# A change to a kernel

A Trainium2 kernel in Tile. Each change is traced through the code before it is run; then its result is given, and at the end why.

## The inputs

From the reference program:

~~~python
kernel_name = 'mk_conv_attn_hybrid_d2_conv_nchw96_f8f633'
~~~

The reference program's inputs, by name, type and shape:

~~~text
x: float32 [8, 96, 64, 64]
L0_conv_ln1_g: float32 [96]
L0_conv_ln1_b: float32 [96]
L0_conv_skip_scale: float32 [96]
L0_conv_ln2_g: float32 [96]
L0_conv_ln2_b: float32 [96]
L0_conv_skip_scale2: float32 [96]
L0_conv_in_proj_w: float32 [384, 96]
L0_conv_conv2d_w: float32 [192, 1, 3, 3]
L0_conv_conv2d_b: float32 [192]
L0_conv_x_proj_w: float32 [4, 38, 192]
L0_conv_dt_projs_w: float32 [4, 192, 6]
L0_conv_dt_projs_b: float32 [4, 192]
L0_conv_A_logs: float32 [768, 16]
L0_conv_Ds: float32 [768]
L0_conv_out_norm_g: float32 [192]
L0_conv_out_norm_b: float32 [192]
L0_conv_out_proj_w: float32 [96, 192]
L0_conv_cab_w1: float32 [32, 96, 3, 3]
L0_conv_cab_b1: float32 [32]
L0_conv_cab_w2: float32 [96, 32, 3, 3]
L0_conv_cab_b2: float32 [96]
L0_conv_ca_w1: float32 [3, 96, 1, 1]
L0_conv_ca_b1: float32 [3]
L0_conv_ca_w2: float32 [96, 3, 1, 1]
L0_conv_ca_b2: float32 [96]
L1_attn_Wqkv: float32 [96, 288]
L1_attn_bqkv: float32 [288]
L1_attn_Wff: float32 [96, 96]
L1_attn_bff: float32 [96]
L1_ffn_W1: float32 [384, 96]
L1_ffn_b1: float32 [384]
L1_ffn_W2: float32 [96, 384]
L1_ffn_b2: float32 [96]
~~~

## The kernel

This version passes the check below. Parts that the changes do not touch are left out, as marked.

~~~python
from contextlib import ExitStack
import numpy as np
import concourse.bass as bass
import concourse.tile as tile
from concourse import mybir
from concourse.masks import make_identity
F32 = mybir.dt.float32
F16 = mybir.dt.float16
BF16 = mybir.dt.bfloat16
F8 = mybir.dt.float8e5
AF = mybir.ActivationFunctionType
ALU = mybir.AluOpType
AX = mybir.AxisListType
PSUM = bass.MemoryType.PSUM
DRAM = bass.MemoryType.DRAM
B, C, H, W = 8, 96, 64, 64
L = H * W
NP = B // 2
DI = 192
NS = 16
K = 4
R = 6
G = 32
CH = 1024
NCH = L // CH
EPS = 1e-5
PR = 76
HD = 16
HID = 384
LN1G, LN1B, SKIP, LN2G, LN2B, SKIP2, CABB2, CAB2, BFF, B2 = range(10)
def phase_a(tc, a, xi_d, zs_d, inp_d, xd_d):
    nc = tc.nc
    with ExitStack() as ctx:
        cp = ctx.enter_context(tc.tile_pool(name="a_const", bufs=1))
        xp = ctx.enter_context(tc.tile_pool(name="a_x", bufs=2))
        sp = ctx.enter_context(tc.tile_pool(name="a_small", bufs=2))
        op = ctx.enter_context(tc.tile_pool(name="a_out", bufs=2))
        bp = ctx.enter_context(tc.tile_pool(name="a_big", bufs=1))
        ps = ctx.enter_context(tc.tile_pool(name="a_ps", bufs=6, space=PSUM))
        pst = ctx.enter_context(tc.tile_pool(name="a_pst", bufs=1, space=PSUM))
        ident = cp.tile([128, 128], F32, name="ident")
        make_identity(nc, ident)
        mean128 = cp.tile([128, 128], F32, name="mean128")
        nc.vector.memset(mean128, 1.0 / 128)
        vec = cp.tile([C, 10], F32, name="vec")
        nc.sync.dma_start(vec, a["vec96"])
        eps = cp.tile([128, 1], F32, name="eps")
        nc.vector.memset(eps, EPS)
        convb = cp.tile([128, 2], F32, name="convb")
        nc.sync.dma_start(convb, a["convb"])
        xwa = cp.tile([128, 2, PR], F32, name="xwa")
        nc.sync.dma_start(xwa, a["xwa"])
        xwb = cp.tile([64, 2, PR], F32, name="xwb")
        nc.sync.dma_start(xwb, a["xwb"])
        win = cp.tile([C, 2 * DI], F32, name="win")
        nc.sync.dma_start(win, a["winT"])
        wmain = cp.tile([C, 9, 128], F32, name="wmain")
        wmix = cp.tile([C, 9, 128], F32, name="wmix")
        nc.vector.memset(wmix, 0.0)
        with tc.tile_pool(name="a_cw", bufs=2) as cw:
            for t in range(9):
                tap = cw.tile([C, DI], F32, name="tap")
# ... lines 63 to 69 left out
        for i in range(2):
            pad = cp.tile([C, H + 2, W + 2], F32, name=f"pad{i}")
            nc.gpsimd.memset(pad, 0.0)
            pads.append(pad)
        for b in range(B):
            p, half = divmod(b, 2)
            xt = xp.tile([128, G, C], F32, name="xt")
            nc.sync.dma_start(xt, a["x"][b].rearrange("(g p c) -> p g c", p=128, c=C))
            st = sp.tile([128, G, 6], F32, name="st")
            tmv = sp.tile([128, G, 2], F32, name="tmv")
# ... lines 80 to 84 left out
            gps = pst.tile([128, 2, G], F32, name="gps")
            nc.tensor.matmul(gps[:, 0, :], mean128, tm, start=True, stop=True)
            gm = sp.tile([128, G], F32, name="gm")
            nc.vector.tensor_copy(gm, gps[:, 0, :])
            q = sp.tile([128, G], F32, name="q")
# ... lines 90 to 93 left out
            r = sp.tile([128, G], F32, name="r")
            nc.scalar.activation(r, gps[:, 1, :], AF.Sqrt, bias=eps)
            nc.vector.reciprocal(r, r)
            s = sp.tile([128, G], F32, name="s")
# ... lines 98 to 101 left out
            nc.vector.tensor_mul(s, s, r)
            def wide(v):
                return v.unsqueeze(2).to_broadcast([128, G, C])
            xn = xp.tile([128, G, C], F32, name="xn")
# ... lines 106 to 110 left out
            for j in range(8):
                tp = ps.tile([128, 512], F32, name="ps")
# ... lines 113 to 123 left out
                ti = ps.tile([128, 512], F32, name="ps")
# ... lines 125 to 128 left out
                if j % 4 == 0:
                    inp = op.tile([C, 2048], F32, name="inp")
# ... lines 131 to 134 left out
            xis = bp.tile([128, L], F32, name="xis")
            mix = bp.tile([128, L], F32, name="mix")
            xiw = bp.tile([128, L], F32, name="xiw")
            mixw = bp.tile([64, L], F32, name="mixw")
            def flipped(t, at):
                return t.rearrange("p (w h) -> p h w", h=H)[:, at.start // W : at.stop // W, :]
            for j in range(8):
                if j % 4 == 0:
                    zss = op.tile([128, 2048], F32, name="zss")
                at = slice(j * 512, j * 512 + 512)
                for w, dst, bias in ((wmain, xis, 0), (wmix, mix, 1)):
                    pc = ps.tile([128, 512], F32, name="ps")
                    for t in range(9):
                        dy, dx = divmod(t, 3)
                        nc.tensor.matmul(
                            pc.rearrange("p (h w) -> p h w", w=W),
                            w[:, t, :],
# ... lines 152 to 154 left out
                        )
                    nc.scalar.activation(dst[:, at], pc, AF.Silu, bias=convb[:, bias : bias + 1])
                pz = ps.tile([128, 512], F32, name="ps")
                nc.tensor.matmul(
                    pz.rearrange("p (h w) -> p h w", w=W),
                    win[:, DI : DI + 128],
                    pad[:, 8 * j + 1 : 8 * j + 9, 1 : W + 1],
                    start=True,
                    stop=True,
                )
                nc.scalar.activation(zss[:, (j % 4) * 512 : (j % 4) * 512 + 512], pz, AF.Silu)
                if j % 4 == 3:
                    cols = slice((j - 3) * 512, (j + 1) * 512)
                    nc.gpsimd.tensor_copy(
                        flipped(xiw, cols), xis[:, cols].rearrange("p (h w) -> p h w", w=W)
                    )
                    nc.gpsimd.tensor_copy(
                        flipped(mixw, cols), mix[0:64, cols].rearrange("p (h w) -> p h w", w=W)
                    )
                    nc.sync.dma_start(xi_d[0][p][half][:, cols], xis[:, cols])
                    nc.sync.dma_start(xi_d[0][p][2][rows, cols], mix[0:64, cols])
                    nc.sync.dma_start(zs_d[p][half][:, cols], zss)
                    nc.sync.dma_start(zs_d[p][2][rows, cols], mix[64:128, cols])
            nc.sync.dma_start(xi_d[1][p][half], xiw)
            nc.sync.dma_start(xi_d[1][p][2][rows, :], mixw)
            for o, main, rest in ((0, xis, mix), (1, xiw, mixw)):
                for j in range(8):
                    if j % 2 == 0:
                        xd = op.tile([PR, 1024], F32, name="xd")
                    at = slice(j * 512, j * 512 + 512)
                    px = ps.tile([128, 512], F32, name="ps")
                    nc.tensor.matmul(px[0:PR, :], xwa[:, o, :], main[:, at], start=True, stop=False)
                    nc.tensor.matmul(
                        px[0:PR, :], xwb[:, o, :], rest[0:64, at], start=False, stop=True
                    )
                    nc.vector.tensor_copy(xd[:, (j % 2) * 512 : (j % 2) * 512 + 512], px[0:PR, :])
                    if j % 2 == 1:
                        nc.sync.dma_start(xd_d[o][b][:, (j - 1) * 512 : (j + 1) * 512], xd)
def phase_s(tc, a, xi_d, xd_d, dl_d, du_d):
    nc = tc.nc
    with ExitStack() as ctx:
        cp = ctx.enter_context(tc.tile_pool(name="s_const", bufs=1))
        wp = ctx.enter_context(tc.tile_pool(name="s_w", bufs=3))
        ps = ctx.enter_context(tc.tile_pool(name="s_ps", bufs=4, space=PSUM))
        dtw = cp.tile([2 * R, K, 3, 128], F32, name="dtw")
        nc.sync.dma_start(dtw, a["dtw"])
        dtb = cp.tile([128, K, 3], F32, name="dtb")
        nc.sync.dma_start(dtb, a["dtb"])
        for p in range(NP):
            for o in range(2):
                for c in range(NCH):
                    at = slice(c * CH, c * CH + CH)
                    xs = []
                    for T in range(3):
                        t = wp.tile([128, CH], F32, name=f"xs{T}")
                        nc.sync.dma_start(t, xi_d[o][p][T][:, at])
                        xs.append(t)
                    for i in range(2):
                        k = o + 2 * i
                        st = wp.tile([2 * R, CH], F32, name="st")
                        r0 = 64 + R * i
                        for b in range(2):
                            nc.sync.dma_start(
                                st[R * b : R * b + R, :], xd_d[o][2 * p + b][r0 : r0 + R, at]
                            )
                        for T in range(3):
                            pd = ps.tile([128, CH], F32, name="ps")
                            for h in range(CH // 512):
                                hs = slice(h * 512, h * 512 + 512)
                                nc.tensor.matmul(
                                    pd[:, hs], dtw[:, k, T, :], st[:, hs], start=True, stop=True
                                )
                            dl = wp.tile([128, CH], F32, name="dl")
                            nc.scalar.activation(
                                dl, pd, AF.Softplus, bias=dtb[:, k, T : T + 1]
                            )
                            nc.sync.dma_start(dl_d[k][p][T][:, at], dl)
                            du = wp.tile([128, CH], F32, name="du")
                            nc.vector.tensor_mul(du, dl, xs[T])
                            part = wp.tile([128, 3, CH], BF16, name="part")
                            nc.scalar.copy(part[:, 0, :], du)
                            nc.vector.tensor_sub(du, du, part[:, 0, :])
                            nc.scalar.copy(part[:, 1, :], du)
                            nc.gpsimd.tensor_sub(part[:, 2, :], du, part[:, 1, :])
                            for s in range(3):
                                nc.sync.dma_start(
                                    du_d[k][p][T][:, 32 * s : 32 * s + 32, at], part[:, s, :]
                                )
class InOrder:
    def __init__(self, tc):
        self.tc, self.last = tc, None
    def matmul(self, *args, **kw):
        traced = self.tc.nc.cur_bb.bb.instructions
        n = len(traced)
        self.tc.nc.tensor.matmul(*args, **kw)
        for i in traced[n:]:
            if i.engine == mybir.EngineType.PE:
                if self.last is not None:
                    self.tc.add_manual_dep(
                        i,
                        self.last.name,
                        mybir.DependencyInfo(
                            mybir.DependencyClass.NoSync, mybir.DependencyReason.DATA
                        ),
                        reason="order",
                    )
                self.last = i
def phase_b(tc, a, xi_d, xd_d, dl_d, du_d, y_d):
    nc = tc.nc
    with ExitStack() as ctx:
        cp = ctx.enter_context(tc.tile_pool(name="b_const", bufs=1))
        bcp = ctx.enter_context(tc.tile_pool(name="b_bc", bufs=4))
        sp = ctx.enter_context(tc.tile_pool(name="b_s", bufs=8))
        wp = ctx.enter_context(tc.tile_pool(name="b_w", bufs=3))
        hcp = ctx.enter_context(tc.tile_pool(name="b_hc", bufs=8))
        ps = ctx.enter_context(tc.tile_pool(name="b_ps", bufs=3, space=PSUM))
        psy = ctx.enter_context(tc.tile_pool(name="b_psy", bufs=1, space=PSUM))
        sel = cp.tile([96, 4, 128], BF16, name="sel")
        with tc.tile_pool(name="b_tmp", bufs=1) as tp:
            self32 = tp.tile([96, 4, 128], F32, name="self32")
            nc.sync.dma_start(self32, a["sel"])
            nc.vector.tensor_copy(sel, self32)
        add = cp.tile([128, 4, 32], F32, name="add")
        nc.sync.dma_start(add, a["add"])
        am = cp.tile([128, K * 3 * 16], F32, name="am")
        nc.sync.dma_start(am, a["alog"])
        nc.scalar.activation(am, am, AF.Exp)
        nc.vector.tensor_scalar_mul(am, am, -1.0)
        dsk = cp.tile([128, K, 3], F32, name="dsk")
        nc.sync.dma_start(dsk, a["ds"])
        dsum = cp.tile([128, 3], F32, name="dsum")
        nc.vector.tensor_add(dsum, dsk[:, 0, :], dsk[:, 1, :])
        nc.vector.tensor_add(dsum, dsum, dsk[:, 2, :])
        nc.vector.tensor_add(dsum, dsum, dsk[:, 3, :])
        ys = [cp.tile([128, L], F32, name=f"y{T}") for T in range(3)]
        pe = InOrder(tc)
        halves = [slice(h * 512, h * 512 + 512) for h in range(CH // 512)]
        jobs = [
            (p, k, ci, T) for p in range(NP) for k in (1, 3, 0, 2)
            for ci in range(NCH) for T in range(3)
        ]
        units = [(job, q, j) for job in range(len(jobs)) for q in range(4) for j in range(4)]
        chunk, carries, bcs, S, pbs, hcs, yps = {}, {}, {}, {}, {}, {}, {}
        def where(job):
            p, k, ci, T = jobs[job]
            c = NCH - 1 - ci if k >= 2 else ci
            return p, k, ci, c, T, slice(c * CH, c * CH + CH)
        def load(job):
            p, k, ci, c, T, at = where(job)
            if T == 0:
                if ci == 0:
                    carries[p, k] = wp.tile([128, 3, 16], F32, name="carry", bufs=2)
                for b in range(2):
                    t = bcp.tile([128, 2, CH], F32, name="bc")
                    for i in range(2):
                        r0 = 32 * (k // 2) + 16 * i
                        nc.sync.dma_start(
                            t[:, i, :],
                            xd_d[k % 2][2 * p + b][r0 : r0 + 16, at]
                            .unsqueeze(1)
                            .to_broadcast([16, 8, CH]),
                        )
                    bcs[job // 3, b] = t
            for j in range(4):
                S[job, j] = sp.tile([96, CH], BF16, name="S")
                nc.sync.dma_start(S[job, j], du_d[k][p][T][j, :, at])
        def spread(u):
            job, q, j = units[u]
            if q == 0 and j == 0:
                load(job)
            pbs[u] = ps.tile([128, CH], F32, name="pb")
            for hs in halves:
                pe.matmul(pbs[u][:, hs], sel[:, q, :], S[job, j][:, hs], start=True, stop=True)
        def scan(u):
            job, q, j = units[u]
            p, k, ci, c, T, at = where(job)
            g = 4 * j + q
            step, last = (-1, 0) if k >= 2 else (1, CH - 1)
            m = bcs[job // 3, j // 2 if T == 2 else T]
            carry = carries[p, k][:, T, g : g + 1]
            dl = wp.tile([128, CH], F32, name="dl", bufs=4)
            nc.sync.dma_start(
                dl,
                dl_d[k][p][T][8 * g : 8 * g + 8, at].unsqueeze(0).to_broadcast([16, 8, CH]),
            )
            ai = (k * 3 + T) * 16 + g
            da = wp.tile([128, CH], F32, name="da")
            nc.scalar.activation(da, dl, AF.Exp, scale=am[:, ai : ai + 1])
            pb = pbs.pop(u)
            nc.vector.tensor_mul(pb, pb, m[:, 0, :])
            hh = wp.tile([128, CH], F32, name="hh")
            nc.vector.tensor_tensor_scan(
                hh[:, ::step], da[:, ::step], pb[:, ::step],
                0.0 if ci == 0 else carry, ALU.mult, ALU.add,
            )
            if ci < NCH - 1:
                nc.scalar.copy(carry, hh[:, last : last + 1])
            hc = hcp.tile([128, CH], F32, name="hc")
            nc.gpsimd.tensor_mul(hc, hh, m[:, 1, :])
            hcs[u] = hc
        def total(u):
            job, q, j = units[u]
            if q == 0:
                yps[job] = psy.tile([128, CH], F32, name="yp")
            for hs in halves:
                for i in range(4):
                    pe.matmul(
                        yps[job][32 * i : 32 * i + 32, hs], add[:, q, :],
                        hcs[u - 3 + i][:, hs],
                        start=(q == 0), stop=(q == 3),
                    )
            for i in range(4):
                hcs.pop(u - 3 + i)
            if q == 3:
                merge(job)
        def merge(job):
            p, k, ci, c, T, at = where(job)
            y, yp = ys[T], yps.pop(job)
            if k % 2:
                m = CH // H
                yv = y.rearrange("p (h w) -> p w h", w=W)[:, c * m : c * m + m, :]
                pv = yp.rearrange("p (w h) -> p w h", h=H)
                if k == 1:
                    nc.vector.tensor_copy(yv, pv)
                else:
                    nc.vector.tensor_add(yv, pv, yv)
                return
            if k == 0:
                xs = wp.tile([128, CH], F32, name="xs", bufs=2)
                nc.sync.dma_start(xs, xi_d[0][p][T][:, at])
                nc.vector.scalar_tensor_tensor(
                    y[:, at], xs, dsum[:, T : T + 1], y[:, at], ALU.mult, ALU.add
                )
            nc.vector.tensor_add(y[:, at], yp, y[:, at])
            if k == 2:
                nc.sync.dma_start(y_d[p][T][:, at], y[:, at])
        ahead = 3
        for u in range(ahead):
            spread(u)
        for u in range(len(units)):
            scan(u)
            if u + ahead < len(units):
                spread(u + ahead)
            if u % 4 == 0 and u > 0:
                total(u - 1)
        total(len(units) - 1)
def phase_c(tc, a, y_d, zs_d, inp_d, x1_d):
    nc = tc.nc
    with ExitStack() as ctx:
        cp = ctx.enter_context(tc.tile_pool(name="c_const", bufs=1))
        lp = ctx.enter_context(tc.tile_pool(name="c_load", bufs=3))
        wp = ctx.enter_context(tc.tile_pool(name="c_work", bufs=3))
        ps = ctx.enter_context(tc.tile_pool(name="c_ps", bufs=4, space=PSUM))
        lo, hi, whole = slice(0, 64), slice(64, 128), slice(0, 128)
        def ones(name, *blocks):
            t = cp.tile([128, 128], F32, name=name)
            nc.vector.memset(t, 0.0)
            for rows, columns in blocks:
                nc.vector.memset(t[rows, columns], 1.0)
            return t
        full = ones("full", (whole, whole))
        adds = {
# ... lines 417 to 424 left out
        eps = cp.tile([128, 1], F32, name="eps")
        nc.vector.memset(eps, EPS)
        vec = cp.tile([C, 10], F32, name="vec")
        nc.sync.dma_start(vec, a["vec96"])
        on = cp.tile([128, 2, 3], F32, name="on")
        nc.sync.dma_start(on, a["on"])
        wo = cp.tile([128, 3, C], F32, name="wo")
        nc.sync.dma_start(wo, a["woT"])
        for p in range(NP):
            for j in range(NCH):
                sl = slice(j * CH, j * CH + CH)
                yt, zt = [], []
                for T in range(3):
                    t = lp.tile([128, CH], F32, name=f"yt{T}")
                    nc.sync.dma_start(t, y_d[p][T][:, sl])
                    yt.append(t)
                    t = lp.tile([128, CH], F32, name=f"zt{T}")
                    nc.sync.dma_start(t, zs_d[p][T][:, sl])
                    zt.append(t)
                def sums(v, T):
                    t = ps.tile([128, CH], F32, name="ps")
                    for h in range(CH // 512):
                        hs = slice(h * 512, h * 512 + 512)
                        src = [q for q in range(3) if (T, q) in adds]
                        for q in src:
                            nc.tensor.matmul(
                                t[:, hs],
                                adds[T, q],
                                v[q][:, hs],
                                start=(q == src[0]),
                                stop=(q == src[-1]),
                            )
                    return t
                for T, t in enumerate([sums(yt, T) for T in range(3)]):
                    nc.vector.scalar_tensor_tensor(
# ... lines 460 to 462 left out
                for T in range(3):
                    t = wp.tile([128, CH], F32, name=f"sq{T}", bufs=2)
                    nc.scalar.activation(t, yt[T], AF.Square)
                    sq.append(t)
                for T in range(3):
                    v = sums(sq, T)
                    rs = wp.tile([128, CH], F32, name="rs")
# ... lines 470 to 480 left out
                for b in range(2):
                    inp = lp.tile([C, CH], F32, name="inp")
                    nc.sync.dma_start(inp, inp_d[2 * p + b][:, sl])
                    po = ps.tile([128, CH], F32, name="ps")
# ... lines 485 to 496 left out
def phase_d(tc, a, x1_d, out):
    nc = tc.nc
    with ExitStack() as ctx:
        cp = ctx.enter_context(tc.tile_pool(name="d_const", bufs=1))
        bp = ctx.enter_context(tc.tile_pool(name="d_big", bufs=2))
        b1p = ctx.enter_context(tc.tile_pool(name="d_big1", bufs=1))
        wp = ctx.enter_context(tc.tile_pool(name="d_work", bufs=2))
        ps = ctx.enter_context(tc.tile_pool(name="d_ps", bufs=3, space=PSUM))
        ps1 = ctx.enter_context(tc.tile_pool(name="d_ps1", bufs=1, space=PSUM))
        def load(name, shape):
            t = cp.tile(shape, F32, name=f"c_{name}")
            nc.sync.dma_start(t, a[name])
            return t
        ones = cp.tile([C, C], F32, name="ones")
        nc.vector.memset(ones, 1.0)
        eps = cp.tile([C, 1], F32, name="eps")
# ... lines 513 to 522 left out
        w1q = cp.tile([C, HID], F8, name="w1q")
        w2q = cp.tile([128, 3, C], F8, name="w2q")
        b1q = cp.tile([128, 3], F8, name="b1q")
        b2q = cp.tile([C, 1], F8, name="b2q")
        b1f = cp.tile([128, 3], F32, name="b1f")
        b2f = cp.tile([C, 1], F32, name="b2f")
# ... lines 529 to 537 left out
        for i in range(2):
            t = cp.tile([C, H + 2, W + 2], F32, name=f"pad{i}")
            nc.gpsimd.memset(t, 0.0)
            pads.append(t)
            t = cp.tile([96, H + 2, W + 2], F32, name=f"gpad{i}")
            nc.gpsimd.memset(t, 0.0)
            gpads.append(t)
        def halves():
            return [slice(h * 512, h * 512 + 512) for h in range(CH // 512)]
        def normalized(v):
            t = ps.tile([128, CH], F32, name="ps")
            for hs in halves():
                nc.tensor.matmul(t[0:C, hs], ones, v[:, hs], start=True, stop=True)
            xc = wp.tile([C, CH], F32, name="xc")
            nc.vector.scalar_tensor_tensor(xc, t[0:C, :], -1.0 / C, v, ALU.mult, ALU.add)
            sq = wp.tile([C, CH], F32, name="sq")
            nc.scalar.activation(sq, xc, AF.Square)
            t = ps.tile([128, CH], F32, name="ps")
            for hs in halves():
                nc.tensor.matmul(t[0:C, hs], ones, sq[:, hs], start=True, stop=True)
            rs = wp.tile([C, CH], F32, name="rs")
# ... lines 559 to 561 left out
        for b in range(B):
            pad, gpad = pads[b % 2], gpads[b % 2]
            x1 = bp.tile([C, L], F32, name="x1")
# ... lines 565 to 576 left out
            def conv(w, src, taps, j):
                t = ps.tile([128, CH], F32, name="ps")
# ... lines 579 to 599 left out
            cb = b1p.tile([C, L], F32, name="cb")
            part = wp.tile([C, NCH], F32, name="part")
# ... lines 602 to 608 left out
            pooled = wp.tile([C, 1], F32, name="pooled")
            nc.vector.tensor_reduce(pooled, part, AX.X, ALU.add)
            pa = ps1.tile([128, 2], F32, name="pa")
            nc.tensor.matmul(pa[0:3, 0:1], ca1, pooled, start=True, stop=True)
            s1 = wp.tile([3, 1], F32, name="s1")
            nc.scalar.activation(s1, pa[0:3, 0:1], AF.Relu, bias=cab1, scale=1.0 / L)
            nc.tensor.matmul(pa[0:C, 1:2], ca2, s1, start=True, stop=True)
            s2 = wp.tile([C, 1], F32, name="s2")
            nc.scalar.activation(s2, pa[0:C, 1:2], AF.Sigmoid, bias=vec[:, CAB2 : CAB2 + 1])
            tn = b1p.tile([C + 1, L], F32, name="tn")
            nc.vector.memset(tn[C : C + 1, :], 1.0)
            vk = ps1.tile([128, C], F32, name="vk")
            for j in range(NCH):
                at = slice(j * CH, j * CH + CH)
                xin = wp.tile([C, CH], F32, name="xin")
# ... lines 624 to 631 left out
                for i in range(CH // 256):
                    pk = ps.tile([128, 2, 512], F32, name="ps")
                    kv = wp.tile([128, 2, 2 * C], F32, name="kv")
# ... lines 635 to 650 left out
            vkm = wp.tile([C, C], F32, name="vkm")
            nc.vector.tensor_mul(vkm, vk[0:C, :], hmask)
            pm = ps1.tile([128, C], F32, name="vk")
            nc.tensor.matmul(pm[0:C, :], vkm, wff, start=True, stop=True)
            mm = wp.tile([C, C], F32, name="mm")
            nc.vector.tensor_copy(mm, pm[0:C, :])
            for j in range(NCH):
                at = slice(j * CH, j * CH + CH)
                pq = ps.tile([128, CH], F32, name="ps")
                for h, hs in enumerate(halves()):
                    t0 = j * CH + h * 512
                    nc.tensor.matmul(
                        pq[0:C, hs], wqkv[:, 0:C], tn[:, t0 : t0 + 512], start=True, stop=True
                    )
                qt = wp.tile([C, CH], F32, name="qt")
                nc.scalar.copy(qt, pq[0:C, :])
                pt = ps.tile([128, CH], F32, name="ps")
                for hs in halves():
                    nc.tensor.matmul(pt[0:C, hs], mm, qt[:, hs], start=True, stop=True)
                t1 = x1[:, at]
                nc.vector.scalar_tensor_tensor(
                    t1, pt[0:C, :], vec[:, BFF : BFF + 1], t1, ALU.add, ALU.add
                )
                xc, rs = normalized(t1)
                x8 = wp.tile([C, CH], F8, name="x8")
                nc.vector.tensor_tensor(x8, xc, rs, ALU.mult, saturate=False)
                h8 = wp.tile([128, 3, CH], F8, name="h8")
                for i in range(3):
                    ph = ps.tile([128, CH], F32, name="ps")
                    for hs in halves():
                        nc.tensor.matmul(
                            ph[:, hs], w1q[:, i * 128 : i * 128 + 128], x8[:, hs],
                            start=True, stop=True,
                        )
                    h16 = wp.tile([128, CH], F16, name="h16")
                    nc.scalar.copy(h16, ph)
                    nc.vector.tensor_scalar(
                        h16, h16, b1f[:, i : i + 1], 0.0, ALU.add, ALU.max
                    )
                    nc.vector.tensor_copy(h8[:, i, :], h16, saturate=False)
                po = ps.tile([128, CH], F32, name="ps")
                for hs in halves():
                    for i in range(3):
                        nc.tensor.matmul(
                            po[0:C, hs], w2q[:, i, :], h8[:, i, hs],
                            start=(i == 0), stop=(i == 2),
                        )
                o16 = wp.tile([C, CH], F16, name="o16")
                nc.scalar.copy(o16, po[0:C, :])
                nc.vector.tensor_scalar(o16, o16, b2f, None, ALU.add)
                nc.gpsimd.tensor_add(t1, t1, o16)
            nc.sync.dma_start(out[b], x1)
def block(tc, a, out):
    with tc.tile_pool(name="dram", bufs=1, space=DRAM) as dp:
        def pairs(name):
            return [
                [dp.tile([128, L], F32, name=f"{name}{p}_{T}") for T in range(3)]
                for p in range(NP)
            ]
        zs_d, y_d = pairs("zs"), pairs("y")
        xi_d = [pairs(f"xi{o}") for o in range(2)]
        dl_d = [pairs(f"dl{k}") for k in range(K)]
        du_d = [
            [
                [dp.tile([4, 96, L], BF16, name=f"du{k}_{p}_{T}") for T in range(3)]
                for p in range(NP)
            ]
            for k in range(K)
        ]
        xd_d = [[dp.tile([PR, L], F32, name=f"xd{o}_{b}") for b in range(B)] for o in range(2)]
        inp_d = [dp.tile([C, L], F32, name=f"inp{b}") for b in range(B)]
        x1_d = [dp.tile([C, L], F32, name=f"x1_{b}") for b in range(B)]
        phase_a(tc, a, xi_d, zs_d, inp_d, xd_d)
        phase_s(tc, a, xi_d, xd_d, dl_d, du_d)
        phase_b(tc, a, xi_d, xd_d, dl_d, du_d, y_d)
        phase_c(tc, a, y_d, zs_d, inp_d, x1_d)
        phase_d(tc, a, x1_d, out)
def layouts(i):
    i = {n: np.asarray(v) for n, v in i.items()}
    l0 = {n[8:]: v for n, v in i.items() if n.startswith("L0_conv_")}
    f = np.float32
    def tiles(v):
        m = np.concatenate([v[..., 128:], v[..., 128:]], -1)
        return np.moveaxis(np.stack([v[..., :128], v[..., :128], m], -1), -2, 0)
    xpw = l0["x_proj_w"]
    xw = np.zeros((DI, 2, PR), f)
    dtw = np.zeros((2 * R, K, 3, 128), f)
    parts = (
        (0, slice(0, 128), 0, slice(0, 128)),
        (1, slice(0, 128), 1, slice(0, 128)),
        (2, slice(0, 64), 0, slice(128, 192)),
        (2, slice(64, 128), 1, slice(128, 192)),
    )
    for k in range(K):
        i0, o = divmod(k, 2)
        xw[:, o, 32 * i0 : 32 * i0 + 32] = xpw[k, R:].T
        xw[:, o, 64 + R * i0 : 64 + R * i0 + R] = xpw[k, :R].T
        for T, rows, b, ch in parts:
            dtw[R * b : R * b + R, k, T, rows] = l0["dt_projs_w"][k, ch, :].T
    sel = np.zeros((3, 4, 8, 4, NS, 8), f)
    add = np.zeros((NS, 8, 4, 4, 8), f)
    for q in range(4):
        for d in range(8):
            sel[:, q, d, q, :, d] = 1
            add[:, d, q, q, d] = 1
    alog = tiles(np.moveaxis(l0["A_logs"].reshape(K, DI, NS), 2, 1))
    alog = alog.reshape(16, 8, K, NS, 3).transpose(3, 1, 2, 4, 0)
# ... lines 758 to 771 left out
    out = {
# ... lines 773 to 778 left out
        "xwb": xw[128:],
        "dtw": dtw,
        "sel": sel.reshape(96, 4, 128),
        "add": add.reshape(128, 4, 32),
        "dtb": tiles(l0["dt_projs_b"]),
        "alog": alog.reshape(128, -1),
        "ds": tiles(l0["Ds"].reshape(K, DI)),
        "on": tiles(np.stack([l0["out_norm_g"], l0["out_norm_b"]])),
        "woT": woT,
        "cabw1": np.tile(l0["cab_w1"].transpose(1, 2, 3, 0).reshape(C, 9, 32), (1, 1, 3)),
        "cabw2": l0["cab_w2"].transpose(2, 1, 3, 0).reshape(96, 3, C),
        "cabb1": np.tile(l0["cab_b1"].reshape(32, 1), (3, 1)),
# ... lines 791 to 801 left out
def kernel(**inputs):
# ... lines 803 to 806 left out
    for name, v in layouts(inputs).items():
        arrays[f"in_{name}"] = v
        args[name] = nc.dram_tensor(
            f"in_{name}", v.shape, mybir.dt.from_np(v.dtype), kind="ExternalInput"
        ).ap()
    out = nc.dram_tensor("out", (B, C, L), F32, kind="ExternalOutput").ap()
# ... lines 813 to 817 left out
~~~

## The check

Each version is built for the chip and then run in the instruction-level simulator with its race detector on. The run must end, and the outputs must be finite and agree with the reference within bounds. A version can fail by a data race, a semaphore race, a deadlock, NaN or inf, wrong values, a read of memory that it has not written, or a refusal by the build. The simulator fills memory that was never written with NaN and refuses most reads of bytes that still belong to an earlier tile. Tile gives a tile its slot at its first write; tiles of one tag take their slots in the order in which the code first writes them, while other ready work may be reordered; a deadlock over slots is found when the kernel is built.

## Change 1, to the kernel above

~~~diff
--- before.py
+++ after.py
@@ -190,56 +190,6 @@
                     nc.vector.tensor_copy(xd[:, (j % 2) * 512 : (j % 2) * 512 + 512], px[0:PR, :])
                     if j % 2 == 1:
                         nc.sync.dma_start(xd_d[o][b][:, (j - 1) * 512 : (j + 1) * 512], xd)
-def phase_s(tc, a, xi_d, xd_d, dl_d, du_d):
-    nc = tc.nc
-    with ExitStack() as ctx:
-        cp = ctx.enter_context(tc.tile_pool(name="s_const", bufs=1))
-        wp = ctx.enter_context(tc.tile_pool(name="s_w", bufs=3))
-        ps = ctx.enter_context(tc.tile_pool(name="s_ps", bufs=4, space=PSUM))
-        dtw = cp.tile([2 * R, K, 3, 128], F32, name="dtw")
-        nc.sync.dma_start(dtw, a["dtw"])
-        dtb = cp.tile([128, K, 3], F32, name="dtb")
-        nc.sync.dma_start(dtb, a["dtb"])
-        for p in range(NP):
-            for o in range(2):
-                for c in range(NCH):
-                    at = slice(c * CH, c * CH + CH)
-                    xs = []
-                    for T in range(3):
-                        t = wp.tile([128, CH], F32, name=f"xs{T}")
-                        nc.sync.dma_start(t, xi_d[o][p][T][:, at])
-                        xs.append(t)
-                    for i in range(2):
-                        k = o + 2 * i
-                        st = wp.tile([2 * R, CH], F32, name="st")
-                        r0 = 64 + R * i
-                        for b in range(2):
-                            nc.sync.dma_start(
-                                st[R * b : R * b + R, :], xd_d[o][2 * p + b][r0 : r0 + R, at]
-                            )
-                        for T in range(3):
-                            pd = ps.tile([128, CH], F32, name="ps")
-                            for h in range(CH // 512):
-                                hs = slice(h * 512, h * 512 + 512)
-                                nc.tensor.matmul(
-                                    pd[:, hs], dtw[:, k, T, :], st[:, hs], start=True, stop=True
-                                )
-                            dl = wp.tile([128, CH], F32, name="dl")
-                            nc.scalar.activation(
-                                dl, pd, AF.Softplus, bias=dtb[:, k, T : T + 1]
-                            )
-                            nc.sync.dma_start(dl_d[k][p][T][:, at], dl)
-                            du = wp.tile([128, CH], F32, name="du")
-                            nc.vector.tensor_mul(du, dl, xs[T])
-                            part = wp.tile([128, 3, CH], BF16, name="part")
-                            nc.scalar.copy(part[:, 0, :], du)
-                            nc.vector.tensor_sub(du, du, part[:, 0, :])
-                            nc.scalar.copy(part[:, 1, :], du)
-                            nc.gpsimd.tensor_sub(part[:, 2, :], du, part[:, 1, :])
-                            for s in range(3):
-                                nc.sync.dma_start(
-                                    du_d[k][p][T][:, 32 * s : 32 * s + 32, at], part[:, s, :]
-                                )
 class InOrder:
     def __init__(self, tc):
         self.tc, self.last = tc, None
@@ -259,16 +209,19 @@
                         reason="order",
                     )
                 self.last = i
-def phase_b(tc, a, xi_d, xd_d, dl_d, du_d, y_d):
+def phase_b(tc, a, xi_d, xd_d, dl_d, du_d, ya_d, ys_d, y_d):
     nc = tc.nc
     with ExitStack() as ctx:
         cp = ctx.enter_context(tc.tile_pool(name="b_const", bufs=1))
         bcp = ctx.enter_context(tc.tile_pool(name="b_bc", bufs=4))
-        sp = ctx.enter_context(tc.tile_pool(name="b_s", bufs=8))
+        sp = ctx.enter_context(tc.tile_pool(name="b_s", bufs=4))
         wp = ctx.enter_context(tc.tile_pool(name="b_w", bufs=3))
         hcp = ctx.enter_context(tc.tile_pool(name="b_hc", bufs=8))
+        yp_ = ctx.enter_context(tc.tile_pool(name="b_y", bufs=3))
+        gp = ctx.enter_context(tc.tile_pool(name="b_bg", bufs=2))
         ps = ctx.enter_context(tc.tile_pool(name="b_ps", bufs=3, space=PSUM))
         psy = ctx.enter_context(tc.tile_pool(name="b_psy", bufs=1, space=PSUM))
+        psg = ctx.enter_context(tc.tile_pool(name="b_psg", bufs=1, space=PSUM))
         sel = cp.tile([96, 4, 128], BF16, name="sel")
         with tc.tile_pool(name="b_tmp", bufs=1) as tp:
             self32 = tp.tile([96, 4, 128], F32, name="self32")
@@ -286,22 +239,86 @@
         nc.vector.tensor_add(dsum, dsk[:, 0, :], dsk[:, 1, :])
         nc.vector.tensor_add(dsum, dsum, dsk[:, 2, :])
         nc.vector.tensor_add(dsum, dsum, dsk[:, 3, :])
-        ys = [cp.tile([128, L], F32, name=f"y{T}") for T in range(3)]
+        dtw = cp.tile([2 * R, K, 3, 128], F32, name="dtw")
+        nc.sync.dma_start(dtw, a["dtw"])
+        dtb = cp.tile([128, K, 3], F32, name="dtb")
+        nc.sync.dma_start(dtb, a["dtb"])
+        yps = psy.tile([128, 2, 256], F32, name="yp")
         pe = InOrder(tc)
         halves = [slice(h * 512, h * 512 + 512) for h in range(CH // 512)]
         jobs = [
             (p, k, ci, T) for p in range(NP) for k in (1, 3, 0, 2)
             for ci in range(NCH) for T in range(3)
         ]
-        units = [(job, q, j) for job in range(len(jobs)) for q in range(4) for j in range(4)]
-        chunk, carries, bcs, S, pbs, hcs, yps = {}, {}, {}, {}, {}, {}, {}
+        units = [(job, j, q) for job in range(len(jobs)) for j in range(4) for q in range(4)]
+        carries, bcs, S, dls, sts, pbs, hcs = {}, {}, {}, {}, {}, {}, {}
         def where(job):
             p, k, ci, T = jobs[job]
             c = NCH - 1 - ci if k >= 2 else ci
             return p, k, ci, c, T, slice(c * CH, c * CH + CH)
-        def load(job):
+        def steps(job):
             p, k, ci, c, T, at = where(job)
             if T == 0:
+                sts[job // 3] = gp.tile([2 * R, CH], F32, name="st", bufs=1)
+                r0 = 64 + R * (k // 2)
+                for b in range(2):
+                    nc.sync.dma_start(
+                        sts[job // 3][R * b : R * b + R, :],
+                        xd_d[k % 2][2 * p + b][r0 : r0 + R, at],
+                    )
+            xs = gp.tile([128, CH], F32, name="xs")
+            nc.sync.dma_start(xs, xi_d[k % 2][p][T][:, at])
+            yield
+            dl = gp.tile([128, CH], F32, name="dls")
+            for hs in halves:
+                pd = psg.tile([128, 512], F32, name="pg")
+                pe.matmul(
+                    pd, dtw[:, k, T, :], sts[job // 3][:, hs], start=True, stop=True
+                )
+                nc.scalar.activation(dl[:, hs], pd, AF.Softplus, bias=dtb[:, k, T : T + 1])
+                yield
+            du = gp.tile([128, CH], F32, name="du", bufs=1)
+            nc.gpsimd.tensor_mul(du, dl, xs)
+            nc.sync.dma_start(dl_d[k][p][T][:, at], dl)
+            yield
+            part = gp.tile([128, 3, CH], BF16, name="part", bufs=1)
+            nc.scalar.copy(part[:, 0, :], du)
+            yield
+            nc.gpsimd.tensor_sub(du, du, part[:, 0, :])
+            yield
+            nc.scalar.copy(part[:, 1, :], du)
+            yield
+            nc.gpsimd.tensor_sub(part[:, 2, :], du, part[:, 1, :])
+            yield
+            for s in range(3):
+                nc.sync.dma_start(du_d[k][p][T][:, 32 * s : 32 * s + 32, at], part[:, s, :])
+            yield
+        def join(p):
+            for T in range(3):
+                yc = gp.tile([128, L], F32, name="yc", bufs=1)
+                nc.sync.dma_start(yc, ys_d[1][p][T])
+                ycv = yc.rearrange("p (w h) -> p h w", h=H)
+                for c in range(NCH):
+                    at = slice(c * CH, c * CH + CH)
+                    rows = slice(c * CH // W, (c + 1) * CH // W)
+                    xs = gp.tile([128, CH], F32, name="jx")
+                    nc.sync.dma_start(xs, xi_d[0][p][T][:, at])
+                    yr = gp.tile([128, CH], F32, name="jy")
+                    nc.sync.dma_start(yr, ys_d[0][p][T][:, at])
+                    yield
+                    nc.scalar.mul(xs, xs, dsum[:, T : T + 1])
+                    yield
+                    nc.gpsimd.tensor_add(yr, yr, xs)
+                    yield
+                    yv = yr.rearrange("p (h w) -> p h w", w=W)
+                    nc.gpsimd.tensor_add(yv, yv, ycv[:, rows, :])
+                    yield
+                    nc.sync.dma_start(y_d[p][T][:, at], yr)
+                    yield
+        def fetch(u):
+            job, j, q = units[u]
+            p, k, ci, c, T, at = where(job)
+            if j == 0 and q == 0 and T == 0:
                 if ci == 0:
                     carries[p, k] = wp.tile([128, 3, 16], F32, name="carry", bufs=2)
                 for b in range(2):
@@ -315,33 +332,34 @@
                             .to_broadcast([16, 8, CH]),
                         )
                     bcs[job // 3, b] = t
-            for j in range(4):
+            if q == 0:
                 S[job, j] = sp.tile([96, CH], BF16, name="S")
                 nc.sync.dma_start(S[job, j], du_d[k][p][T][j, :, at])
+            g = 4 * j + q
+            dls[u] = wp.tile([128, CH], F32, name="dl", bufs=5)
+            nc.sync.dma_start(
+                dls[u],
+                dl_d[k][p][T][8 * g : 8 * g + 8, at].unsqueeze(0).to_broadcast([16, 8, CH]),
+            )
+        def weight(u):
+            job, j, q = units[u]
+            return bcs[job // 3, j // 2 if job % 3 == 2 else job % 3]
         def spread(u):
-            job, q, j = units[u]
-            if q == 0 and j == 0:
-                load(job)
+            job, j, q = units[u]
             pbs[u] = ps.tile([128, CH], F32, name="pb")
             for hs in halves:
                 pe.matmul(pbs[u][:, hs], sel[:, q, :], S[job, j][:, hs], start=True, stop=True)
         def scan(u):
-            job, q, j = units[u]
+            job, j, q = units[u]
             p, k, ci, c, T, at = where(job)
             g = 4 * j + q
             step, last = (-1, 0) if k >= 2 else (1, CH - 1)
-            m = bcs[job // 3, j // 2 if T == 2 else T]
             carry = carries[p, k][:, T, g : g + 1]
-            dl = wp.tile([128, CH], F32, name="dl", bufs=4)
-            nc.sync.dma_start(
-                dl,
-                dl_d[k][p][T][8 * g : 8 * g + 8, at].unsqueeze(0).to_broadcast([16, 8, CH]),
-            )
             ai = (k * 3 + T) * 16 + g
             da = wp.tile([128, CH], F32, name="da")
-            nc.scalar.activation(da, dl, AF.Exp, scale=am[:, ai : ai + 1])
+            nc.scalar.activation(da, dls.pop(u), AF.Exp, scale=am[:, ai : ai + 1])
             pb = pbs.pop(u)
-            nc.vector.tensor_mul(pb, pb, m[:, 0, :])
+            nc.vector.tensor_mul(pb, pb, weight(u)[:, 0, :])
             hh = wp.tile([128, CH], F32, name="hh")
             nc.vector.tensor_tensor_scan(
                 hh[:, ::step], da[:, ::step], pb[:, ::step],
@@ -350,54 +368,80 @@
             if ci < NCH - 1:
                 nc.scalar.copy(carry, hh[:, last : last + 1])
             hc = hcp.tile([128, CH], F32, name="hc")
-            nc.gpsimd.tensor_mul(hc, hh, m[:, 1, :])
+            nc.gpsimd.tensor_mul(hc, hh, weight(u)[:, 1, :])
             hcs[u] = hc
         def total(u):
-            job, q, j = units[u]
-            if q == 0:
-                yps[job] = psy.tile([128, CH], F32, name="yp")
-            for hs in halves:
+            job, j, q = units[u]
+            p, k, ci, c, T, at = where(job)
+            yp = yps[:, j % 2, :]
+            for n in range(4):
                 for i in range(4):
                     pe.matmul(
-                        yps[job][32 * i : 32 * i + 32, hs], add[:, q, :],
-                        hcs[u - 3 + i][:, hs],
-                        start=(q == 0), stop=(q == 3),
-                    )
+                        yp[32 * i : 32 * i + 32, :], add[:, n, :],
+                        hcs[u - 3 + n][:, 256 * i : 256 * i + 256],
+                        start=(n == 0), stop=(n == 3),
+                    )
+            for n in range(4):
+                hcs.pop(u - 3 + n)
+            y = yp_.tile([128, 256], F32, name="y")
+            o = k % 2
+            if k < 2:
+                nc.scalar.copy(y, yp)
+                nc.sync.dma_start(ya_d[o][p][T][c, j], y)
+                return
+            prev = yp_.tile([128, 256], F32, name="prev")
+            nc.sync.dma_start(prev, ya_d[o][p][T][c, j])
+            nc.vector.tensor_add(y, yp, prev)
             for i in range(4):
-                hcs.pop(u - 3 + i)
-            if q == 3:
-                merge(job)
-        def merge(job):
-            p, k, ci, c, T, at = where(job)
-            y, yp = ys[T], yps.pop(job)
-            if k % 2:
-                m = CH // H
-                yv = y.rearrange("p (h w) -> p w h", w=W)[:, c * m : c * m + m, :]
-                pv = yp.rearrange("p (w h) -> p w h", h=H)
-                if k == 1:
-                    nc.vector.tensor_copy(yv, pv)
-                else:
-                    nc.vector.tensor_add(yv, pv, yv)
-                return
-            if k == 0:
-                xs = wp.tile([128, CH], F32, name="xs", bufs=2)
-                nc.sync.dma_start(xs, xi_d[0][p][T][:, at])
-                nc.vector.scalar_tensor_tensor(
-                    y[:, at], xs, dsum[:, T : T + 1], y[:, at], ALU.mult, ALU.add
+                nc.sync.dma_start(
+                    ys_d[o][p][T][
+                        32 * j : 32 * j + 32, c * CH + 256 * i : c * CH + 256 * i + 256
+                    ],
+                    y[32 * i : 32 * i + 32, :],
                 )
-            nc.vector.tensor_add(y[:, at], yp, y[:, at])
-            if k == 2:
-                nc.sync.dma_start(y_d[p][T][:, at], y[:, at])
-        ahead = 3
+        def beside():
+            for job in range(2, len(jobs)):
+                yield job - 1, steps(job)
+                p, k, ci, T = jobs[job]
+                if p > 0 and k == 1 and ci == 1 and T == 0:
+                    yield len(jobs), join(p - 1)
+        todo = [g for g in beside()]
+        for job in range(2):
+            for _ in steps(job):
+                pass
+        ahead, early = 3, 4
+        def finish(before):
+            for g in [g for g in todo if g[0] < before]:
+                for _ in g[1]:
+                    pass
+                todo.remove(g)
+        for u in range(early):
+            fetch(u)
         for u in range(ahead):
             spread(u)
         for u in range(len(units)):
+            if u + early < len(units):
+                if (u + early) % 16 == 0:
+                    finish((u + early) // 16)
+                fetch(u + early)
             scan(u)
             if u + ahead < len(units):
                 spread(u + ahead)
             if u % 4 == 0 and u > 0:
                 total(u - 1)
+            else:
+                while todo:
+                    for g in todo:
+                        if g[0] <= u // 16 + 1 or g[0] == len(jobs):
+                            break
+                    else:
+                        break
+                    if next(g[1], g) is not g:
+                        break
+                    todo.remove(g)
         total(len(units) - 1)
+        for _ in join(NP - 1):
+            pass
 def phase_c(tc, a, y_d, zs_d, inp_d, x1_d):
     nc = tc.nc
     with ExitStack() as ctx:
@@ -708,6 +752,14 @@
                 for p in range(NP)
             ]
         zs_d, y_d = pairs("zs"), pairs("y")
+        ys_d = [pairs(f"ys{o}") for o in range(2)]
+        ya_d = [
+            [
+                [dp.tile([NCH, 4, 128, 256], F32, name=f"ya{o}_{p}_{T}") for T in range(3)]
+                for p in range(NP)
+            ]
+            for o in range(2)
+        ]
         xi_d = [pairs(f"xi{o}") for o in range(2)]
         dl_d = [pairs(f"dl{k}") for k in range(K)]
         du_d = [
@@ -721,8 +773,7 @@
         inp_d = [dp.tile([C, L], F32, name=f"inp{b}") for b in range(B)]
         x1_d = [dp.tile([C, L], F32, name=f"x1_{b}") for b in range(B)]
         phase_a(tc, a, xi_d, zs_d, inp_d, xd_d)
-        phase_s(tc, a, xi_d, xd_d, dl_d, du_d)
-        phase_b(tc, a, xi_d, xd_d, dl_d, du_d, y_d)
+        phase_b(tc, a, xi_d, xd_d, dl_d, du_d, ya_d, ys_d, y_d)
         phase_c(tc, a, y_d, zs_d, inp_d, x1_d)
         phase_d(tc, a, x1_d, out)
 def layouts(i):
~~~

### Trace

1. The hunks in order.
 - `phase_s` goes. With it go its three-deep `s_w` slots, its `s_ps` PSUM tiles, and the phase order "all `dl_d`/`du_d`, then scan".
 - Pools: `b_s` drops from 8 to 4 buffers. New are `b_y` (3), `b_bg` (2) and `b_psg` (1 PSUM). The resident `ys` tiles leave; `dtw`, `dtb` and one fixed tile `yps` `[128, 2, 256]` arrive. Units become `(job, j, q)`.
 - `load` gives way to `fetch(u)` (reads `bc`, `S`, `dl`); new are `steps(job)` (generator, fills `dl_d`/`du_d`) and `join(p)` (generator, `ys_d` to `y_d`).
 - `scan` takes `dls.pop(u)` and `weight(u)`.
 - `total` writes half banks of `yps`, then `ya_d` (k < 2) or `ys_d` (k >= 2). `merge` goes.
 - `beside`, `todo`, `finish` and a new main loop interleave the generators.
 - `block` makes the DRAM tiles `ys_d` and `ya_d` and drops the call of `phase_s`.

2. PSUM room. `pb` is 4 KiB, two banks, times 3 gives 6. `yp` is 2*256*4 = 2048 bytes, one bank. `pg` is one bank. The total is 8, which fits the eight banks of the Trainium skill's PSUM page.

3. SBUF room. Constants are about 9 KiB; `bc` 32, `S` 8, `da` 12, `hh` 12, `dl` 20, `hc` 32, `y` and `prev` 6. `b_bg` holds `st` 4, `xs` 8, `dls` 8, `du` 4, `part` 6, `yc` 16, `jx` 8, `jy` 8, which is 62. The sum is about 195 KiB with the small temporary, against about 208 usable. It fits with more than 5 KiB spare.

4. Do the half-bank groups in `total` destroy each other? For u = 3, j = 0, the matmuls run n = 0..3, and i = 0..3 picks partitions `32*i`. Each i is its own quadrant, and `start=(n == 0)` opens each quadrant once before its n = 1..3 additions. For u = 7, j = 1 the start clears the bits of the bank's quadrants, but the j = 0 group has already had `stop` and only its data is still read. By the PSUM page only bits are cleared, not data. PE queue order is kept by `InOrder`, and the fixed tile gives Tile its bank dependencies against the ACT or DVE reader.

5. Does the new layout name the right channels? `add` maps row (s, d) to column 8*n + d, so partition 32*i + 8*n + d holds channel 32*j + 8*n + d at columns 256*i onward. The four DMAs put `y[32 * i : 32 * i + 32, :]` at rows `32 * j` and columns `c * CH + 256 * i`. They agree. `ya_d[o][p][T][c, j]` is written by k = 1 before k = 3 reads it, and by k = 0 before k = 2, in the order `(1, 3, 0, 2)`.

6. Slot counts. `fetch(u + 4)` precedes `scan(u)`, so `dl` has u..u+4 live: 5 slots of 5. `spread(u + 3)` follows `scan(u)`: 3 of 3 for `pb`. `hc` has u-4..u live at a total: 5 of 8. `S` holds at most two js at once, of 4. No cycle comes from these.

7. Are `dl_d` and `du_d` traced as written before `fetch` reads them? Jobs 0 and 1 run before the loop. Job n has key n - 1. At u = 12, `finish(1)` drains keys below 1, which is none, and job 1 is done already. At u = 28, `finish(2)` drains key 1, job 2, then `fetch(32)` reads job 2. The last, at u = 192*16 - 20, is `finish(191)`, which drains key 190, job 191. Closed by `g[0] < before`.

8. Engine legality of the moved work. GpSimd takes `du`, `dl`, `xs`, `part`, `yr` and `ycv`, all SBUF; PSUM is read only by ACT (`pd`, `yp`) and DVE. `tensor_add(y, yp, prev)` has one PSUM input. This is legal.

9. When does `join` run? `todo = [g for g in beside()]` exhausts `beside` at once, so `todo` holds steps(2..191) with keys 1..190 and also join(0), join(1), join(2) with key `len(jobs)`, 4*4*4*3 = 192. The picker is `if g[0] <= u // 16 + 1 or g[0] == len(jobs): break`, in a `for` that goes past entries that do not qualify. Does the list position hold join(0) back until its p is finished?

10. By hand. `steps` yields 9 times: loads, two halves, `du`, copy, sub, copy, sub, stores. u = 0 takes the `else` branch, because `u > 0` is false. Key 1 qualifies (1 <= 1), so steps(2) advances at u = 0, 1, 2, 3, 5, 6, 7, 9, 10: nine advances. At u = 11 `next(g[1], g)` returns `g`, so `todo.remove(g)` runs and the `while` goes round again. Key 2 needs 2 <= 0 + 1, which is false, as are 3, 4 and so on. The scan then reaches join(0), whose key 192 equals `len(jobs)`, and it breaks there. join(0) is advanced at u = 11.

11. What join(0) reads there: `nc.sync.dma_start(yc, ys_d[1][p][T])` with p = 0, T = 0, the whole `[128, 4096]` tile, and then `ys_d[0][0][0][:, 0:1024]`. The only writer of `ys_d` is `total` with k >= 2. Jobs run k = 1 first for 4*3 = 12 jobs, so k = 3 begins at job 12, u = 192, and k = 2 at job 36, u = 576. Nothing has written `ys_d` at u = 11. Tile derives dependencies from what was traced earlier, so the later writes are ordered after this read rather than before it. No line orders it otherwise.

12. Can it escape by schedule? No. The trace order is fixed Python, and the read has no earlier writer of that name. Later trips do the same: u = 13..15 advance join(0) further, and join(1) and join(2) follow early too. Their results would go to `y_d`, and the last `join(NP - 1)` alone is placed after its data. Unwritten DRAM bytes are NaN in the simulator, so NaN would be the next consequence.

13. Weighing. Banks, slots, layout, engine rules and the `steps`/`fetch` order close. The early join(0) is certain on every schedule: it reads the DRAM tile `ys_d[1][0][0]` before anything writes it. The forecast is a read of never-written memory, whether caught at the build or at the DMA. NaN in the values is the second way it might be reported.

Verdict before the run: it reads memory that it has not written, or goes out of bounds (chance of passing: 3 in 100).

### Result

The version produced NaN or inf.

~~~text
NonfiniteError: ys10_0_93 has 524288 nan elements, 100%
~~~

## Trying a fix

Steps 10 and 11 found this. `ys10_0_93` is the DRAM tile `ys_d[1][0][0]`; its 524288 elements are 128 * 4096, all unwritten when `join(0)` loads `yc`. The repair must hold each `join` until its p is totalled, without blocking later `steps` entries; the picker decides that.

~~~diff
--- before.py
+++ after.py
@@ -405,5 +405,5 @@
                 p, k, ci, T = jobs[job]
                 if p > 0 and k == 1 and ci == 1 and T == 0:
-                    yield len(jobs), join(p - 1)
+                    yield len(jobs) + p - 1, join(p - 1)
         todo = [g for g in beside()]
         for job in range(2):
@@ -433,5 +433,5 @@
                 while todo:
                     for g in todo:
-                        if g[0] <= u // 16 + 1 or g[0] == len(jobs):
+                        if g[0] <= u // 16 + 1 or len(jobs) <= g[0] < len(jobs) + jobs[u // 16][0]:
                             break
                     else:
~~~

`join(0)` gets key 192 and first qualifies at u = 769, after `total(767)` at u = 768 wrote the last part of p = 0. The other joins wait likewise. Each needs 61 advances; 48 jobs leave about three spare advances each, so `join(2)` ends before the loop does. Keys above 191 stay outside `finish`. Tile counts and space do not change. A numerical or scheduling fault hidden behind the NaN remains possible but looks unlikely. Chance of passing: 88 in 100.

The patched version passed the check.

The run confirms that the key and the gate in the picker cure the fault: each `join` is now traced after every store of its p. A `join` has 60 yields (3 * 4 * 5), so it takes 60 advances as step 10 counts them, not 61; the call after them only ends it. The patched version was not run on a chip. Of the change it gives up only the early trips of `join`, which were the fault; background steps still run beside the scan. Appending each `join` to `todo` after the last `total` of its p would do too.

## Why change 1 failed

The rule comes from the code and the check's text: `ys_d` is written only by `total` with `k >= 2`, and in the simulator DRAM that was never written holds NaN. Before the change `merge` added into resident `ys` tiles and stored `y_d` at k = 2, after the data it needed.

A chip would be harmed too, by the code: `join(0)` would add old DRAM contents into what it stores to `y_d`, with no later rewrite (not run).

The trace in hindsight. The cause was reached, but the message differs in kind from the first choice: step 13 forecast "a read of never-written memory", and ranked "NaN in the values" as "the second way it might be reported"; NaN is what was reported. Steps 10 and 11 decided it, and both hold. The result settles the doubt in step 13 about the build: it did not refuse the version. Steps 2 to 8 are supported by the patched version, which keeps the lines they treat and changes only the key of `join` and the picker's test. No step rested on left-out lines.

To carry over. When background work is moved into generators collected in a list, check that the picker itself tests readiness: a generator's place in the list, or where it was yielded, delays nothing if the picker skips unready entries. Compare its first possible trip with the last trip that writes what it reads.
